# A change to a kernel

A Trainium2 kernel in raw Bass. Each change is traced through the code before it is run; then its result is given, and at the end why.

## The inputs

The reference program's inputs, by name, type and shape:

~~~text
x: float32 [625, 768]
src: int32 [10000]
dst: int32 [10000]
edge_type_4: int32 [10000]
L0_gnn_W1: float32 [4, 768, 768]
L0_gnn_root1: float32 [768, 768]
L0_gnn_b1: float32 [768]
L0_gnn_W2: float32 [4, 768, 768]
L0_gnn_root2: float32 [768, 768]
L0_gnn_b2: float32 [768]
L0_gnn_W3: float32 [4, 768, 768]
L0_gnn_root3: float32 [768, 768]
L0_gnn_b3: float32 [768]
L1_gnn_W1: float32 [768, 768]
L1_gnn_b1: float32 [768]
L1_gnn_W2: float32 [768, 768]
L1_gnn_b2: float32 [768]
L2_gnn_W1: float32 [768, 1024]
L2_gnn_a_src1: float32 [4, 256]
L2_gnn_a_dst1: float32 [4, 256]
L2_gnn_b1: float32 [1024]
L2_gnn_g1: float32 [1024]
L2_gnn_be1: float32 [1024]
L2_gnn_Wr1: float32 [768, 1024]
L2_gnn_br1: float32 [1024]
L2_gnn_W2: float32 [1024, 768]
L2_gnn_a_src2: float32 [1, 768]
L2_gnn_a_dst2: float32 [1, 768]
L2_gnn_b2: float32 [768]
L2_gnn_g2: float32 [768]
L2_gnn_be2: float32 [768]
L2_gnn_Wr2: float32 [1024, 768]
L2_gnn_br2: float32 [768]
L3_gnn_W1: float32 [768, 768]
L3_gnn_a_src1: float32 [8, 96]
L3_gnn_a_dst1: float32 [8, 96]
L3_gnn_b1: float32 [768]
L3_gnn_W2: float32 [768, 768]
L3_gnn_a_src2: float32 [1, 768]
L3_gnn_a_dst2: float32 [1, 768]
L3_gnn_b2: float32 [768]
~~~

## The kernel

This version passes the check below. Parts that the changes do not touch are left out, as marked.

~~~python
from contextlib import ExitStack
import concourse.bass as bass
from concourse import mybir
F32 = mybir.dt.float32
F32R = mybir.dt.float32r
BF16 = mybir.dt.bfloat16
FP16 = mybir.dt.float16
I32 = mybir.dt.int32
I16 = mybir.dt.int16
ALU = mybir.AluOpType
ACT = mybir.ActivationFunctionType
AX = mybir.AxisListType
N = 625
D = 768
E = 10000
BP = 125
NB = N // BP
KC = D // 128
# ... lines 19 to 34 left out
HID = 1024
HEADS2, C2 = 4, 256
HEADS3, C3 = 8, 96
# ... lines 38 to 45 left out
PIECES = [(0, 384), (384, 384)]
K8 = HID // 128
# ... lines 48 to 56 left out
WPITCH = HW + 2 * HEADS3
BASE_L1 = RLAYERS * L0_CHUNKS
BASE_L2 = BASE_L1 + 2 * gemm_chunks(KC, PIECES)
BASE_L2B = BASE_L2 + 2 * gemm_chunks(KC, PIECES1)
BASE_L3 = BASE_L2B + 2 * gemm_chunks(K8, PIECES)
NCHUNKS = BASE_L3 + 2 * gemm_chunks(KC, PIECES)
# ... lines 63 to 65 left out
class Attention:
    def __init__(self, before, heads, c, k, pieces, residual, chunk, loops, events, kept):
# ... lines 68 to 84 left out
        self.head0 = g.head0 + g.heads if g else 0
# ... lines 86 to 88 left out
        if residual:
            first = list(range(NB)) if g is None else [2, 0, 1, 3, 4]
# ... lines 91 to 107 left out
        self.out_banks = 2 if self.by_head else 3 if residual else 4
        self.p_ring, self.g_ring = 4, 2
        self.source0 = (0 if g.index == 0 else g.source0 + len(g.tiles)) if g else 0
    def free_count(self, i):
        last = [j for j in range(i) if self.banks[j] == self.banks[i]]
        return self.gemm0 + last[-1] + 1 if last else 0
    def parts_of_tile(self, j):
        return self.part0 + max(i for i, p in enumerate(self.parts) if p[1] == j) + 1
    def parts_of_turn(self, v):
        return self.part0 + max(i for i, p in enumerate(self.parts) if p[0] == v) + 1
    def blocks_of_turn(self, v):
        return self.tile0 * NB + min(4 * (v + 1), len(self.tiles) * NB)
    def turns_within(self, tiles):
        return self.turns if tiles == len(self.tiles) else tiles * NB // 4
    def pair_bank(self, h):
        return 5 if self.residual else 4 if self.by_head else 2
# ... lines 124 to 134 stand in the diff
A_ROWS = (("L2_gnn_a_src1", "L2_gnn_a_dst1"), ("L2_gnn_a_src2", "L2_gnn_a_dst2"),
          ("L3_gnn_a_src1", "L3_gnn_a_dst1"), ("L3_gnn_a_src2", "L3_gnn_a_dst2"))
PRE_RING = 4
def score_chunks():
    return [(i, p, k) for i, q in enumerate(LAYERS) for p in range(len(q.pieces)) for k in range(q.k)]
def score_slots():
    halves = [(1, 0, i) for i in range(H_UNITS)] + [(1, 1, i) for i in range(2 * NB, H_UNITS)]
    halves += [(2, 0, i) for i in range(1, H_UNITS)]
    chunks, table = list(range(len(PRE))), {}
    for at in halves:
        if chunks:
            n = 2 if PRE[chunks[0]][0] in (1, 3) else 1
            table[at], chunks = chunks[:n], chunks[n:]
    assert not chunks
    return table
PRE = score_chunks()
PRE_SLOTS = score_slots()
class Memory:
    def __init__(self, nc):
# ... lines 154 to 164 left out
        ah = xn + D * NB * 4
# ... lines 166 to 177 left out
        self.xn = at("x_nat", [128, NB, D], F32, xn)
# ... lines 179 to 185 left out
        self.bias0 = at("rgcn_bias", [128, RLAYERS, D], F32, bias)
# ... lines 187 to 238 left out
        self.before = at("strictly_before", [128, BP], BF16, tail + 3072)
# ... lines 240 to 256 left out
        self.xres = at("x_residual", [128, NB, D], F32, ah)
# ... lines 258 to 264 left out
        self.bias1 = at("gcn_bias", [128, 2, D], F32, bias)
        self.counts_f = at("counts_wide", [128, 2, N], F32, bias)
        self.al_neg2 = at("al_src_slope_negative", [128, NB, HEADS3], F32, bias + 5056)
# ... lines 268 to 278 left out
        self.par = [at("par0", [128, HID], F32, h), at("par1", [128, HID], F32, tail),
                    None, at("par3", [128, HID], F32, x + 40000)]
        self.dest0 = [at("dest_even", [128, HID], F32, ah + 56416 + 25024), self.par[3]]
        self.par0b = at("par0b", [128, D], F32, h + 3072)
        self.xh8 = at("x8T_hi", [128, K8, N], F32R, x)
        self.xl8 = at("x8T_lo", [128, K8, N], F32R, x + 20000)
        cols = small + 512
        self.al = at("al", [128, NB, 2 * HEADS3], F32, ah + 99008)
        (self.al_src2, self.al_max) = (at(n, [128, NB, HEADS3], F32, ah + 99008 + 320 + 160 * i) for i, n in enumerate(
            ("al_src_slope", "al_max")))
        self.row12 = at("row_steep_flat", [128, 2, NB, HEADS3], F32, bias + 8832)
        self.al_parts = at("al_parts", [128, NB * 2 * HEADS3], F32R, bias + 8832)
        self.row_sel = at("row_select", [128, HEADS3], F32R, bias + 9152)
        self.al_sum = at("al_sum", [128, NB, HEADS3], F32, ah + 99008 + 640)
        self.row1, self.row2 = self.row12[:, 0, :, :], self.row12[:, 1, :, :]
        self.al_steep = at("al_src_steep", [128, NB, HEADS3], F32, ah + 56416 + 23840)
# ... lines 295 to 304 left out
        self.pre_part = at("score_parts", [128, K8, 2], F32, ah + 15360 + 9216)
# ... lines 306 to 309 left out
def program(nc, x, src, dst, etype, weights, rgcn_bias, gcn_bias, vec, out):
    ctx = ExitStack()
    with ctx:
        nc.disable_value_cache = True
        mem = Memory(nc)
        ps = ctx.enter_context(nc.psum_tensor("psum", [128, 8 * 512], F32))
        def sem(name):
            return ctx.enter_context(nc.semaphore(name))
# ... lines 318 to 370 left out
        xT_lo_ready = sem("xT_lo_ready")
# ... lines 372 to 384 left out
        res_biased = sem("res_biased")
# ... lines 386 to 393 left out
        UNITS = 2 * NB
        T_L1 = UNITS * (1 + RLAYERS)
# ... lines 396 to 443 left out
                for t in range(GROUP):
                    out.append(("tile", s, t))
                    if (s, t) in WEIGHTS_AFTER:
                        out.append(("weights",) + WEIGHTS_AFTER[s, t])
                    if (s, t) in COPY_AFTER:
                        out.append(("copy",) + COPY_AFTER[s, t])
                    if t in ROOTS_AFTER[s]:
                        out.append(("root",) + roots.pop(0))
                    if s and t >= 14 and t % 5 == 4 and (t - 14) // 5 < NB:
                        out.append(("odd", s - 1, (t - 14) // 5))
                out.append(("sweep", s))
                if s < SWEEPS - 1:
                    out.append(("root",) + roots.pop(0))
            return out
        plan = adjacency_plan()
        block = ctx.enter_context(nc.Block())
        gemm_done = sem("gemm_done")
        gemm_read = sem("gemm_read")
        params_loaded = sem("params_loaded")
        b2_loaded = sem("b2_loaded")
        pre_loaded = [sem(f"pre_loaded{i}") for i in range(PRE_RING)]
        pre_rows_loaded = [sem(f"pre_rows_loaded{i}") for i in range(2)]
        pre_used = sem("pre_used")
        pre_sums = sem("pre_sums")
        sums_moved = sem("sums_moved")
        wa_ready = sem("wa_ready")
        al_split = sem("al_split")
        al_copied = sem("al_copied")
        al_turned = sem("al_turned")
        al_ready = sem("al_ready")
        row_sent = sem("row_sent")
        row_kept = sem("row_kept")
        max_done = sem("max_done")
        cols_ready = sem("cols_ready")
        flat_sent = sem("flat_sent")
        flat_kept = sem("flat_kept")
        pair_sent = sem("pair_sent")
        tile_scored = sem("tile_scored")
        tile_exp = sem("tile_exp")
        tile_ready = sem("tile_ready")
# ... lines 484 to 506 left out
        T_Q = [T_L1 + (1 + i) * UNITS for i in range(4)]
# ... lines 508 to 526 left out
        def made_by_vector(q, h, k):
            return scored(q, h, k) - LATE * (h if q is Q2 else HEADS3 if q is Q3 else 0)
        def made_late(h, k):
            return LATE * h + k - (NB - LATE) + 1
# ... lines 531 to 539 left out
        def turned_part(q, v, first, last):
            return bank(q.turn_banks[v % len(q.turn_banks)], (first - 4 * v) * BP, (last - 4 * v) * BP)
        def blocks(t):
            return t.rearrange("p (c n) -> p c n", c=NB)
        def head_out(h):
            return ps[0:BP, h % 2 * 512:h % 2 * 512 + NB * Q2.w].rearrange("p (m w) -> p m w", m=NB)
        def bias_strip(h):
            return mem.par[1][0:BP, h * C3:(h + 1) * C3].rearrange("p (a c) -> p a c", a=1).to_broadcast([BP, NB, C3])
        def strip(h):
            return mem.resid[0:BP, :, h * C3:(h + 1) * C3]
        def unit_bank(q, u):
            a, width = q.units[u]
            return bank(q.out_bank(u), 0, width)
        def dest0(b):
            return mem.dest0[b % 2][0:BP, :]
        X8_BANKS = [4, 3] * 3 + [5, 6, 7, 4]
        EXPS_AHEAD = [(), range(NB), (), range(2)]
# ... lines 557 to 563 stand in the diff
            return mem.br1[0][0:BP, a:a + width] if a < HW else mem.br1[1][0:BP, a - HW:a - HW + width]
        def feat(q, m, h0=0, h1=None):
            v = mem.feat[0:BP, 0:NB * q.heads * q.w].rearrange("p (m h w) -> p m h w", m=NB, h=q.heads)
            return v[:, m, h0:q.heads if h1 is None else h1, 0:q.c]
        def feat_flat(q, m, a, e):
            v = mem.feat[0:BP, 0:NB * q.heads * q.w].rearrange("p (m n) -> p m n", m=NB)
            return v[:, m, a:e]
        def features_of(q, piece):
            a, width = piece
            h, out = a // q.c, []
            while h * q.c < a + width:
                p, e = max(a, h * q.c), min(a + width, (h + 1) * q.c)
                out.append((h, p - h * q.c, e - h * q.c, p - a))
                h += 1
            return out
        def masks_at(layer, n):
# ... lines 580 to 593 left out
        def _(sp):
            for i, v in enumerate((src, dst, etype)):
                sp.dma_start(mem.edges_i[0:BP, i, :], v.rearrange("(p t) -> p t", t=ET)).then_inc(edges_loaded, 16)
            sp.dma_start(mem.xn[0:BP, :, :], x.rearrange("(m p) d -> p m d", p=BP)).then_inc(x_loaded, 16)
            sp.dma_start(mem.bias0[0:BP, :, :].rearrange("p l d -> p (l d)"),
                         rgcn_bias.rearrange("(a l) d -> a (l d)", a=1).to_broadcast([BP, RLAYERS * D])
# ... lines 600 to 611 left out
            for m in range(NB):
                sp.dma_start(mem.xres[0:BP, m, :], x.rearrange("(m p) d -> p m d", p=BP)[:, m, :]).then_inc(res_loaded, 16)
# ... lines 614 to 619 left out
            sp.dma_start(mem.bias1[0:BP, :, :].rearrange("p l d -> p (l d)"),
                         gcn_bias.rearrange("(a l) d -> a (l d)", a=1).to_broadcast([BP, 2 * D])
# ... lines 622 to 628 left out
            for m in range(NB - 1):
                sp.wait_ge(normed[5], m + 1)
                sp.dma_start(o[:, m, :], mem.xres[0:BP, m, :]).then_inc(stored, 16)
            sp.wait_ge(half_normed, 1)
            sp.dma_start(o[:, NB - 1, HW:D], mem.xres[0:BP, NB - 1, HW:D]).then_inc(stored, 16)
            sp.wait_ge(stored, 16 * (NB + 1))
        @block.gpsimd
        def _(pool):
# ... lines 637 to 742 left out
            def q0_gain(b):
                pool.wait_ge(normed[2], b + 1)
                nc.gpsimd.tensor_tensor(dest0(b), dest0(b), mem.par[1][0:BP, :], ALU.mult).then_inc(gained, 1)
# ... lines 746 to 753 left out
            pool.wait_ge(params_loaded, 16 * 3)
# ... lines 755 to 769 left out
            def skip_row(m):
                x = mem.xres[0:BP, m, :]
                nc.gpsimd.tensor_tensor(x, x, mem.par[3][0:BP, 0:D], ALU.add).then_inc(rows_added, 1)
            def q1_residual(m):
                r = mem.resid[0:BP, m, 0:D]
                pool.wait_ge(gemm_read, Q1.gemm0 + NB * (len(Q1.pieces) + 1) + m + 1)
                nc.gpsimd.tensor_tensor(r, r, mem.xres[0:BP, m, :], ALU.add).then_inc(bias_added, 1)
            def q1_gain(b):
                pool.wait_ge(normed[3], b + 1)
                nc.gpsimd.tensor_tensor(mem.xres[0:BP, b, :], mem.xres[0:BP, b, :], mem.par[0][0:BP, 0:D], ALU.mult
                                        ).then_inc(gained, 1)
            split_to(Q1.chunk + 24)
            pool.wait_ge(params_loaded, 16 * 7)
            nc.gpsimd.tensor_tensor(mem.par[3][0:BP, 0:D], mem.par[3][0:BP, 0:D], mem.par0b[0:BP, :], ALU.add
                                    ).then_inc(rows_added, 1)
            pool.wait_ge(rows_added, 1)
            for m in range(NB):
                skip_row(m)
            split_to(Q1.end)
            pool.wait_ge(rows_added, 1 + NB)
            for b in range(NB):
                if b == NB - 1:
                    split_to(Q1.end + 3)
                q1_residual(b)
                if b:
                    q1_gain(b - 1)
            split_to(Q1.end + 7)
            q1_gain(NB - 1)
            split_to(Q2.end + 8)
            pool.wait_ge(params_loaded, 16 * 8)
            pool.wait_ge(tile_ready, made_by_vector(Q1, 0, NB - 1))
            late_counts = [mem.counts_f[0:BP, 0, :], mem.counts_f[0:BP, 1, :], mem.par0b[0:BP, 0:N]]
# ... lines 802 to 809 stand in the diff
                    nc.gpsimd.tensor_tensor(t, t, counts, ALU.mult).then_inc(late_ready, 1)
            def unit_bias(h):
                pool.wait_ge(part_read, Q2.unit0 + h + 1)
                nc.gpsimd.tensor_tensor(strip(h), strip(h), bias_strip(h), ALU.add).then_inc(elu_in, 1)
            def unit_sum(h):
                e, t = mem.elu[0:BP, h % 2, :, :], strip(h)
                pool.wait_ge(elu_out, h + 1)
                nc.gpsimd.tensor_scalar(e, e, 1.0, -1.0, ALU.min, ALU.add).then_inc(elu_low, 1)
# ... lines 818 to 836 stand in the diff
                for i in range(2):
                    act.wait_ge(turned, u0 + (2 * m + i + 1))
                    u = unit(k, m, i)
                    nc.scalar.activation(unit_out(dst_hi, u), unit_in(turn_bank(2 * m + i, banks), u), func
                                         ).then_inc(xT_hi_ready, 1)
            act.wait_ge(consts_ready, 1)
            for r in range(NREL):
                ins = nc.scalar.activation(mem.cnt[:, r, NB - 1, :], mem.iota[:, :], ACT.Copy, scale=0.0)
            ins.then_inc(counts_cleared, 1)
            def read_bank(m):
                nc.scalar.activation(mem.packed[0:BP, m, 0:512], bank(m), ACT.Copy).then_inc(sweep_read, 1)
            def read_tails(s):
                act.wait_ge(sweep_done, s + 1)
                act.wait_ge(decoded, s * PER_SWEEP)
                nc.scalar.activation(mem.packed[0:BP, 0:4, 512:NC],
                                     bank(5).rearrange("p (m n) -> p m n", m=4)[:, :, 0:TAIL], ACT.Copy
# ... lines 853 to 885 left out
            def sources(tiles):
                act.wait_ge(negatives_ready, 1)
                at = MADE_BY_ACT.index(tiles[0])
                for i, (s, t) in enumerate(tiles):
# ... lines 890 to 894 left out
                for i, (s, t) in enumerate(tiles):
# ... lines 896 to 961 left out
            pre_order = list(PRE_SLOTS)
            def load_chunk(c):
# ... lines 964 to 966 left out
                if k == 0:
                    if n >= 2:
                        ends = [x for x, o in enumerate(PRE) if o[2] == LAYERS[o[0]].k - 1]
# ... lines 970 to 983 left out
            for m in range(NB):
                turn_hi(UNITS, KC, mem.xh, ACT.Relu, m, FIRST_BANKS)
            for l in range(1, RLAYERS):
# ... lines 987 to 997 left out
                if l < RLAYERS - 1:
                    for m in range(NB):
                        turn_hi(l * UNITS + UNITS, KC, mem.xh, ACT.Relu, m, WIDE_BANKS)
# ... lines 1001 to 1016 left out
            def x_res(m):
                return mem.xres[0:BP, m, :]
            in_steps((std(0), 0), (norm(0, x_nat, x_res), 1), (hi(T_L1 - UNITS, KC, mem.xh, banks=WIDE_BANKS), 2))
# ... lines 1020 to 1028 left out
            for layer in range(2):
                for n in range(2 * NB):
                    gcn_hi(layer, n)
                if layer == 0:
                    for p in range(UNITS):
                        turn_hi_g(p)
            def load_row(name, row, width):
                act.dma_start(row[0:BP, 0:width],
                              vec[name].rearrange("(a n) -> a n", a=1).to_broadcast([BP, width])
                              ).then_inc(params_loaded, 16)
# ... lines 1039 to 1050 left out
            def keep_flat(q, h):
                if apart(q, h):
                    act.wait_ge(flat_sent, h)
                else:
                    act.wait_ge(pair_sent, q.head0 + h - HEADS2 + 1)
# ... lines 1056 to 1060 left out
            def source_below(h, k):
                t = source_tile(Q2, h, k)
                act.wait_ge(tile_scored, scored(Q2, h, k))
                nc.scalar.activation(t, t, ACT.Relu, bias=mem.al_neg2[0:BP, k, h:h + 1], scale=-1.0).then_inc(below_zero, 1)
            def source_exp_below(h, k):
                t = source_tile(Q2, h, k)
                act.wait_ge(below_zero, made_late(h, k))
                nc.scalar.activation(t, t, ACT.Exp, scale=-1.0).then_inc(tile_exp, 1)
# ... lines 1069 to 1079 left out
            def feature_product(q, loads={}):
                n = len(q.pieces)
                for g, bank_ in enumerate(q.banks[0:NB * n]):
                    piece, m = g // NB, g % NB
                    if m == 0 and piece:
                        split_hi(q.chunk + (piece + 1) * q.k + 8)
                    elif g == NB - 1:
                        split_hi(q.chunk + WRING)
                    act.wait_ge(gemm_done, q.gemm0 + g + 1)
                    if g < NB:
                        ins = nc.scalar.activation(mem.al[0:BP, m, 0:2 * q.heads], bank(bank_, HW, HW + 2 * q.heads), ACT.Copy)
                        if g == NB - 1:
                            ins.then_inc(al_ready, 1)
                    a, width = q.pieces[piece % n]
                    b = bank(bank_, 0, width)
                    if a % q.c == 0 and width % q.c == 0:
                        ins = nc.scalar.activation(feat(q, m, a // q.c, (a + width) // q.c),
                                                   b.rearrange("p (h c) -> p h c", c=q.c), ACT.Copy)
                    else:
                        for h, p, e, off in features_of(q, (a, width)):
                            ins = nc.scalar.activation(feat_flat(q, m, h * q.w + p, h * q.w + e),
                                                       b[:, off:off + e - p], ACT.Copy)
                    ins.then_inc(gemm_read, 1)
                    if g == NB - 1:
                        act.wait_ge(al_turned, q.index + 1)
                        w, a = 2 * q.heads, row_col(q)
                        nc.scalar.activation(mem.al_T[0:w, 0:4 * BP], ps[0:w, a:a + 4 * BP], ACT.Copy)
                        nc.scalar.activation(mem.al_T[0:w, 4 * BP:N], ps[0:w, a + 512:a + 512 + BP], ACT.Copy).then_inc(al_copied, 1)
                        if q.index:
                            split_hi(q.chunk + q.k + 10)
                            if not q.by_head:
                                keep_flat(q, 0)
                            for k in EXPS_AHEAD[q.index]:
                                source_exp(q, 0, k)
                        else:
                            split_hi(q.chunk + q.k + 8)
                    elif piece == 1 and q is Q2 and m == 2:
                        keep_flat(q, 0)
                    elif piece == 1 and q is Q3 and m < NB - len(EXPS_AHEAD[3]):
                        source_exp(q, 0, len(EXPS_AHEAD[3]) + m)
                    if g in loads:
                        load_row(*loads[g])
                    if m == NB - 1:
                        for step, h in q.kept_after.get(piece, ()):
                            split_hi(q.chunk + q.k + step + 7)
                            keep_row(h)
# ... lines 1126 to 1149 left out
            par = mem.par
            act.wait_ge(out_done, OUT_L1 + NB)
            act.wait_ge(sums_moved, 1)
            for args in (("L2_gnn_b1", par[0], HID), ("L2_gnn_g1", par[1], HID)):
                load_row(*args)
            in_steps((std(1), 0), (hi(T_Q[0], KC, mem.xh), 1), (norm(1, x_nat, x_res), 0))
            split_hi(Q0.chunk + KC + 4)
            act.wait_ge(counts_kept, 1)
            def load_part(name, row, a, width, done):
                act.dma_start(row[0:BP, 0:width],
                              vec[name][a:a + width].rearrange("(a n) -> a n", a=1).to_broadcast([BP, width])
                              ).then_inc(done, 16)
            load_part("L2_gnn_br1", mem.br1[0], 0, HW, params_loaded)
            feature_product(Q0)
            split_hi(Q0.chunk + 26)
            act.wait_ge(max_done, HEADS2 * NB)
            load_part("L2_gnn_br1", mem.br1[1], HW, HID - HW, br1_loaded)
# ... lines 1167 to 1173 left out
            load_row("L2_gnn_be1", par[0], HID)
# ... lines 1175 to 1179 left out
            for j in range(4 * NB + 7):
# ... lines 1181 to 1191 left out
                if j - 1 in X8_AT:
                    turn_hi_unit(T_Q[1], K8, mem.xh8, X8_AT[j - 1], X8_BANKS)
# ... lines 1194 to 1196 left out
            load_part("L2_gnn_b2", par[1], 0, D, b2_loaded)
            split_hi(Q0.end + AHEAD)
            feature_product(Q1, {NB - 1: ("L2_gnn_br2", par[3], D), NB + 1: ("L2_gnn_be2", mem.par0b, D),
                                 NB + 3: ("L2_gnn_g2", par[0], D)})
            def q1_read(b, half):
# ... lines 1202 to 1204 left out
                out_scaled(Q1, 2 * b + half, mem.xres[0:BP, b, a:a + HW])
            split_hi(Q1.chunk + 25)
            for i in range(NB + 1):
                residual_read(Q1, i)
            for s in range(NB + 2):
                if s + 1 < NB:
                    residual_read(Q1, NB + s + 1)
                if s == NB - 1:
                    split_hi(Q1.end + 7)
                if s < NB:
                    q1_read(s, 0)
                elif s == NB:
                    split_hi(Q1.end + AHEAD)
                if 0 <= s - 2 < NB:
                    turn_hi(T_Q[2], KC, mem.xh, ACT.Copy, s - 2)
                if 0 <= s - 1 < NB:
                    std(4)(s - 1)
                    norm(4, x_res, x_res)(s - 1)
                if s < NB:
                    q1_read(s, 1)
                    std(3)(s)
# ... lines 1226 to 1230 stand in the diff
                if h < LAST:
                    act.wait_ge(elu_in, h + 1)
                else:
                    act.wait_ge(last_biased, 1)
                if h >= 2:
                    act.wait_ge(layer_ready, NB + h - 1)
                nc.scalar.activation(mem.elu[0:BP, h % 2, :, :], strip(h), ACT.Exp).then_inc(elu_out, 1)
                if h < LAST:
                    nc.scalar.activation(strip(h), strip(h), ACT.Relu).then_inc(elu_pos, 1)
            def turn_hi_x3(n):
                m, i = X3_UNITS[n]
                u = unit(KC, m, i)
                act.wait_ge(turned, T_Q[3] + n + 1)
                nc.scalar.activation(unit_out(mem.xh, u), unit_in(X3_BANKS[n], u), ACT.Copy).then_inc(xT_hi_ready, 1)
            def head_read(h):
                act.wait_ge(z_ready, len(Q0.units) + NB + h + 1)
                for m in range(NB):
                    ins = nc.scalar.activation(strip(h)[:, m, :], head_out(h)[:, m, 0:C3], ACT.Copy,
                                               scale=mem.z[0:BP, m, h % 2:h % 2 + 1])
                ins.then_inc(part_read, 1)
            def head_exps(h):
# ... lines 1252 to 1258 stand in the diff
            head_exps(0)
            for h in range(HEADS3):
                if h == LAST:
                    for n in range(NB):
                        turn_hi_x3(n)
                if h:
                    head_read(h - 1)
                if h + 1 < HEADS3:
                    keep_flat(Q2, h + 1)
                    head_exps(h + 1)
                if h:
                    elu_exp(h - 1)
                split_hi(min(chunks_split[0] + 3, Q2.end + AHEAD))
# ... lines 1272 to 1278 stand in the diff
                norm(5, x_nat, x_res)(s)
            std(5)(NB - 1)
            norm(5, lambda m: x_nat(m)[:, 0:HW], lambda m: x_res(m)[:, 0:HW])(NB - 1)
            act.wait_ge(normed[5], NB)
            act.dma_start(out.rearrange("(m p) d -> p m d", p=BP)[:, NB - 1, 0:HW], mem.xres[0:BP, NB - 1, 0:HW]
                          ).then_inc(stored, 16)
        @block.vector
        def _(dve):
            steps = [0]
            def link(ins):
                steps[0] += 1
                ins.then_inc(vchain, 1)
                dve.wait_ge(vchain, steps[0])
            def turn_lo(u0, k, dst_hi, dst_lo, relu, m, banks=RING_BANKS):
                for i in range(2):
                    dve.wait_ge(xT_hi_ready, u0 + (2 * m + i + 1))
# ... lines 1295 to 1301 left out
                    ins.then_inc(xT_lo_ready, 1)
            dve.wait_ge(edges_loaded, 48)
            for i, t in enumerate((mem.src_f, mem.dst_f, mem.typ_f)):
# ... lines 1305 to 1343 left out
            def fill(b):
# ... lines 1345 to 1355 left out
                for k, data in enumerate((mem.key_h, mem.code_h)):
# ... lines 1357 to 1509 left out
            def x_nat(m, a=0, e=D):
                return mem.xn[0:BP, m, a:e]
            def x_res(m, a=0, e=D):
                return mem.xres[0:BP, m, a:e]
# ... lines 1514 to 1575 left out
            def weight_sum(raw, row, out):
# ... lines 1577 to 1580 left out
                return nc.vector.tensor_tensor_reduce(
                    out=mem.pre_out[:, n % 2, 0:raw.shape[-1]], in0=raw, in1=row, scale=1.0, scalar=0.0,
# ... lines 1583 to 1701 left out
            for m in range(NB):
                lo(UNITS, relu=True, banks=FIRST_BANKS)(m)
            dve.wait_ge(xT_lo_ready, 2 * UNITS)
            extra_columns()
            for l in range(1, RLAYERS):
# ... lines 1707 to 1712 left out
                if l < RLAYERS - 1:
                    in_steps((lambda m: root_sum(l, 1, m), 0),
                             (lo(l * UNITS + UNITS, relu=True, banks=WIDE_BANKS), 1))
                    dve.wait_ge(xT_lo_ready, (l + 2) * UNITS)
# ... lines 1717 to 1722 left out
            in_steps((rgcn_out, 0), (shift(0), 1), (lo(T_L1 - UNITS, banks=WIDE_BANKS), 2))
            dve.wait_ge(xT_lo_ready, T_L1)
# ... lines 1725 to 1728 left out
            def masks(n):
# ... lines 1730 to 1734 left out
                row = bank(7, 0, e - a)
                nc.vector.tensor_scalar(mem.mask_loop[0:BP, m, a:e], row, 0.0, NEG, ALU.is_equal, ALU.mult)
                ins = nc.vector.tensor_scalar(mem.mask_plain[0:BP, m, a:e], row, 0.0, NEG, ALU.is_equal, ALU.mult)
                if a <= m * BP < e:
                    link(ins)
                    link(nc.vector.tensor_tensor(mem.diag[0:BP, :], row[:, m * BP - a:m * BP - a + BP],
# ... lines 1741 to 1759 left out
            def turn_lo_g(p):
                dve.wait_ge(xT_hi_ready, T_L1 + p + 1)
                u = unit(KC, *G_UNITS[p])
                nc.vector.scalar_tensor_tensor(unit_out(mem.xl, u), unit_in(G_BANKS[p], u), 0.0,
                                               unit_out(mem.xh, u).bitcast(F32), ALU.max, ALU.subtract
                                               ).then_inc(xT_lo_ready, 1)
            for layer in range(2):
                for n in range(NB):
                    gcn_h_lo(layer, n)
                for m in range(NB):
                    gcn_h_lo(layer, NB + m)
                    n = gcn_sums(layer, 0, m, mem.bias1[0:BP, layer, 0:HW])
                    if layer:
                        dve.wait_ge(out_read, n)
                        res_first_half(m, mem.bias1[0:BP, 1, HW:D])
                if layer == 0:
                    for m in range(NB):
                        gcn_sums(0, 1, m, mem.bias1[0:BP, 0, HW:D])
                        for p in G_BEHIND[m]:
                            turn_lo_g(p)
                    turn_lo_g(UNITS - 1)
                    dve.wait_ge(xT_lo_ready, T_L1 + UNITS)
# ... lines 1782 to 1787 left out
            in_steps((gcn_out, 0), (shift(1), 0), (lo(T_Q[0]), 1))
# ... lines 1789 to 1813 left out
            def largest(q, h, m):
# ... lines 1815 to 1817 left out
                elif m == 0:
                    dve.wait_ge(row_sent, q.head0 + h + 1)
                done = (q.head0 + h) * NB + m
# ... lines 1821 to 1827 left out
            def columns(q, h):
                dve.wait_ge(max_done, (q.head0 + h + 1) * NB)
# ... lines 1830 to 1834 left out
                ins.then_inc(cols_ready, 1)
            parts_made = {q.index: 0 for q in LAYERS}
            def probs(q, tiles):
                cnt = mem.cnt_loop if q.loops else mem.ctot
                end = [i for i, part in enumerate(q.parts) if part[0] < q.turns_within(tiles)][-1] + 1
# ... lines 1840 to 1854 left out
            def score(q, h, k):
                if k == 0:
                    dve.wait_ge(pair_sent, q.head0 + h - HEADS2 + 1)
                    dve.wait_ge(flat_kept, q.head0 + h - HEADS2 + 1)
# ... lines 1859 to 1863 left out
            def finish(q, h, k):
                cnt, t = mem.cnt_loop if q.loops else mem.ctot, source_tile(q, h, k)
                dve.wait_ge(tile_exp, scored(q, h, k))
                nc.vector.scalar_tensor_tensor(t, t, 1.0, cnt[0:BP, k, 0:N], ALU.min, ALU.mult).then_inc(tile_ready, 1)
# ... lines 1868 to 1878 left out
            def lo_unit(u0, k, dst_hi, dst_lo, n, banks):
                dve.wait_ge(xT_hi_ready, u0 + n + 1)
                u = unit(k, n // 2, n % 2)
                nc.vector.tensor_tensor(unit_out(dst_lo, u), unit_in(turn_bank(n, banks), u), unit_out(dst_hi, u).bitcast(F32),
                                        ALU.subtract).then_inc(xT_lo_ready, 1)
# ... lines 1884 to 1886 left out
            def q0_out(b):
                t, r = dest0(b), mem.resid[0:BP, b, :]
                dve.wait_ge(gained, b + 1)
                dve.wait_ge(params_loaded, 16 * 4)
                link(nc.vector.tensor_tensor(t, t, mem.par[0][0:BP, :], ALU.add))
                dve.wait_ge(bias_added, 11 + b)
                nc.vector.scalar_tensor_tensor(r, t, 0.0, r, ALU.max, ALU.add).then_inc(layer_ready, 1)
            def steep_or_flat(q, j):
                h, b = q.tiles[j]
                dve.wait_ge(cols_ready, h + 1)
# ... lines 1897 to 1901 left out
            def q0_feature_bias(p):
                dve.wait_ge(gemm_read, Q0.gemm0 + NB * (p + 1))
                f = mem.feat[0:BP, 0:NB * Q0.heads * Q0.w].rearrange("p (m n) -> p m n", m=NB)
                for h, u, v, off in features_of(Q0, Q0.pieces[p]):
                    t = f[:, :, h * Q0.w + u:h * Q0.w + v]
                    b = mem.par[0][0:BP, h * C2 + u:h * C2 + v].rearrange("p (a c) -> p a c", a=1).to_broadcast([BP, NB, v - u])
                    nc.vector.tensor_tensor(t, t, b, ALU.add).then_inc(feat_biased, 1)
            def q1_feature_bias(m):
                dve.wait_ge(gemm_read, Q1.gemm0 + NB * len(Q1.pieces))
                f = feat_flat(Q1, m, 0, D)
                nc.vector.tensor_tensor(f, f, mem.par[1][0:BP, 0:D], ALU.add).then_inc(feat_biased, 1)
            scores_begin(Q0)
            dve.wait_ge(params_loaded, 16 * 3)
# ... lines 1915 to 1922 left out
            for j in range(4 * NB + 7):
# ... lines 1924 to 1943 left out
                if j - 1 in X8_AT:
                    lo_unit(T_Q[1], K8, mem.xh8, mem.xl8, X8_AT[j - 1], X8_BANKS)
            def q1_stat(b, half):
                dve.wait_ge(part_read, Q1.unit0 + 2 * b + half + 1)
                a = 0 if half else HW
                return stat(b, 1 - half, x_res(b, a, a + HW))
            def q1_out(b):
                t = x_res(b)
                dve.wait_ge(gained, NB + b + 1)
                link(nc.vector.tensor_tensor(t, t, mem.resid[0:BP, b, 0:D], ALU.add))
                stat(b, 0, x_res(b, 0, HW))
                link(stat(b, 1, x_res(b, HW, D)))
                var(4, b)
            scores_begin(Q1)
            scores_of(Q1, 0)
            for step in (score, finish):
                for k in range(NB):
                    step(Q1, 0, k)
# ... lines 1962 to 1964 left out
            for s in range(NB + 2):
                if s < NB:
                    dve.wait_ge(part_done, Q1.unit0 + 2 * s + 1)
                    inverse(mem.z[0:BP, s, 0:1], bank(Q1.out_bank(2 * s), HW, HW + 1), False).then_inc(z_ready, 1)
                    q1_stat(s, 0)
                if 0 <= s - 2 < NB:
                    turn_lo(T_Q[2], KC, mem.xh, mem.xl, False, s - 2)
# ... lines 1972 to 1982 left out
                inverse(mem.z[0:BP, :, h % 2], head_out(h)[:, :, C3], True).then_inc(z_ready, 1)
            def last_head():
                e, t, z = mem.elu[0:BP, LAST % 2, :, :], strip(LAST), mem.z[0:BP, :, LAST % 2:LAST % 2 + 1]
                dve.wait_ge(part_done, Q2.unit0 + HEADS3)
                link(inverse(mem.z[0:BP, :, LAST % 2], head_out(LAST)[:, :, C3], True))
                link(nc.vector.tensor_tensor(t, head_out(LAST)[:, :, 0:C3], z.to_broadcast([BP, NB, C3]), ALU.mult))
                nc.vector.tensor_tensor(t, t, bias_strip(LAST), ALU.add).then_inc(last_biased, 1)
                dve.wait_ge(elu_out, HEADS3)
                link(nc.vector.tensor_scalar(e, e, 1.0, -1.0, ALU.min, ALU.add))
                nc.vector.scalar_tensor_tensor(t, t, 0.0, e, ALU.max, ALU.add).then_inc(last_ready, 1)
            def turn_lo_x3(n):
                m, i = X3_UNITS[n]
                u = unit(KC, m, i)
                dve.wait_ge(xT_hi_ready, T_Q[3] + n + 1)
                nc.vector.tensor_tensor(unit_out(mem.xl, u), unit_in(X3_BANKS[n], u), unit_out(mem.xh, u).bitcast(F32),
                                        ALU.subtract).then_inc(xT_lo_ready, 1)
# ... lines 1999 to 2007 stand in the diff
            head_scores(0)
# ... lines 2009 to 2016 stand in the diff
                    head_scores(h + 1)
            for n in range(NB):
                turn_lo_x3(n)
            last_head()
            for n in range(NB, 2 * NB):
                turn_lo_x3(n)
            dve.sem_inc(part_read, 1)
            def last_half(b, half):
                dve.wait_ge(part_done, Q3.unit0 + 2 * b + half + 1)
                a = 0 if half else HW
                t = mem.xn[0:BP, b, a:a + HW]
                dve.wait_ge(res_biased, b + 1)
                link(nc.vector.scalar_tensor_tensor(t, bank(Q3.out_bank(2 * b + half), 0, HW), mem.z[0:BP, b, 0:1],
                                                    x_res(b, a, a + HW), ALU.mult, ALU.add))
                dve.sem_inc(part_read, 1)
                return stat(b, 1 - half, t)
            scores_begin(Q3)
            scores_of(Q3, 0)
            for k in range(NB):
                score(Q3, 0, k)
                if k:
                    finish(Q3, 0, k - 1)
            finish(Q3, 0, NB - 1)
            for s in range(NB):
                dve.wait_ge(part_done, Q3.unit0 + 2 * s + 1)
                link(inverse(mem.z[0:BP, s, 0:1], bank(Q3.out_bank(2 * s), HW, HW + 1), True))
# ... lines 2043 to 2050 left out
        def _(pe):
            def of(t):
                return lambda m, c: t[0:BP, m, c * 128:(c + 1) * 128]
            def turn(k, column, u0, m, banks=RING_BANKS):
                for i in range(2):
                    q = 2 * m + i
                    used = [p for p in range(q) if turn_bank(p, banks) == turn_bank(q, banks)]
                    if used:
                        pe.wait_ge(xT_lo_ready, u0 + used[-1] + 1)
                    b = turn_bank(q, banks) * 512
                    for j, (c, _) in enumerate(unit(k, m, i)):
# ... lines 2062 to 2078 left out
            def aggregate(counts, s, slot, i, after_gemm, free=None, width=HW):
                pe.wait_ge(h_lo_ready, i + 1)
                p = span(s)
                for m in range(NB):
                    if s == 0 and free is not None:
                        pe.wait_ge(out_read, free + m + 1)
                    o, a = bank(m, 0, width), counts[0:p, s, nodes(m)]
# ... lines 2086 to 2092 left out
            def over_piece(counts, r, a, e):
                for s in range(NB):
                    ins = nc.tensor.matmul(ps[0:BX, 7 * 512:7 * 512 + e - a], mem.pick[0:BP, s, 0:BX],
                                           counts(s)[:, a:e], start=(s == 0), stop=(s == NB - 1))
                ins.then_inc(over_done, 1)
            def gcn_sum(layer, f, m):
                if m == 0:
                    pe.wait_ge(h_lo_ready, H_L1 + layer * 2 * NB + (f + 1) * NB)
                    if layer == 0 and f == 0:
                        pe.wait_ge(xT_lo_ready, T_L1)
# ... lines 2103 to 2167 left out
            def begin_first():
# ... lines 2169 to 2171 left out
                pe.wait_ge(xT_lo_ready, UNITS)
# ... lines 2173 to 2176 left out
            def begin_sweep(s):
                for i, b in enumerate((5, 6, 0, 1, 2, 3, 4)):
# ... lines 2179 to 2221 left out
            def over(n, counts, a, e):
# ... lines 2223 to 2226 left out
                over_piece(counts, n, a, e)
# ... lines 2228 to 2256 left out
            def product(l, f, i):
# ... lines 2258 to 2260 left out
                if l == 1 and f == 0 and i < 2:
                    pe.wait_ge(xT_lo_ready, UNITS + 2 * (i + 1))
# ... lines 2263 to 2267 left out
            def agg(l, f, i):
# ... lines 2269 to 2276 left out
                if l and f == 0 and i == 0:
                    pe.wait_ge(xT_lo_ready, (l + 1) * UNITS)
# ... lines 2279 to 2306 left out
            def turn_out(l):
                def stage(m):
                    pe.wait_ge(root_read, (l - 1) * 2 * NB + NB + m + 1)
                    turn(KC, of(mem.xn), l * UNITS + UNITS, m, WIDE_BANKS)
                    if m == NB - 2:
                        pe.wait_ge(xT_lo_ready, l * UNITS + UNITS + 2)
                        product(l + 1, 0, 0)
                return stage
            def turn_normed(n, u0, banks=RING_BANKS):
                def stage(m):
                    pe.wait_ge(normed[n], m + 1)
                    turn(KC, of(mem.xres), u0, m, banks)
                return stage
            def gcn_product(layer, f, s):
# ... lines 2321 to 2324 left out
                elif layer == 0 and n == 2:
                    pe.wait_ge(xT_lo_ready, T_L1 - UNITS + 7)
                elif layer == 0:
                    pe.wait_ge(root_read, (RLAYERS - 1) * 2 * NB - 1 + n)
                if layer == 0 and f == 0:
                    pe.wait_ge(xT_lo_ready, T_L1 - UNITS + 2 * (s + 1))
                elif f == 0:
                    pe.wait_ge(xT_lo_ready, T_L1 + max(G_UNITS.index((s, 0)), G_UNITS.index((s, 1))) + 1)
# ... lines 2333 to 2340 left out
            for m in range(NB):
                pe.wait_ge(out_read, OUT_L - NB + (NB if m == 3 else m + 1))
                turn(KC, of(mem.xn), UNITS, m, FIRST_BANKS)
# ... lines 2344 to 2350 left out
            def turn_first(m):
                if m >= NB - 2:
                    gcn_product(0, 0, m - (NB - 2))
                turn_normed(0, T_L1 - UNITS, WIDE_BANKS)(m)
# ... lines 2355 to 2366 left out
            def gcn_turn(p):
# ... lines 2368 to 2370 left out
                if used:
                    pe.wait_ge(xT_lo_ready, T_L1 + used[-1] + 1)
# ... lines 2373 to 2375 left out
                for j, (c, _) in enumerate(unit(KC, m, i)):
# ... lines 2377 to 2382 left out
            for layer in range(2):
                for s in range(NB):
                    if layer or s >= 2:
                        gcn_step(layer, 0, s)
                    if layer and s == 0:
                        gcn_turn(UNITS - 1)
# ... lines 2389 to 2397 left out
            def first_piece(q, xh, xl, u0, m):
                pe.wait_ge(xT_lo_ready, u0 + (NB + m + 1 if q.index == 3 else 2 * (m + 1)))
# ... lines 2400 to 2450 left out
            def send_row(q, h):
                if h == 0:
                    pe.wait_ge(al_copied, q.index + 1)
                else:
                    pe.wait_ge(max_done, (q.head0 + h) * NB)
                w = 2 * q.heads
                for p, e, a, z in score_pieces(row_col(q)):
                    one, row = mem.row_sel[0:w, h:h + 1], mem.al_T[0:w, a:z]
                    if (z - a) % 2:
                        one, row = one.bitcast(F32), row.bitcast(F32)
                    ins = nc.tensor.matmul(ps[0:BP, p:e], one.to_broadcast([w, BP]), row, start=True, stop=True)
                ins.then_inc(row_sent, 1)
            def send_columns(q, h):
                pe.wait_ge(cols_ready, q.head0 + h + 1)
# ... lines 2465 to 2468 left out
                for i in (1, 0):
                    for m in range(NB):
                        row = mem.row12[0:BP, i, m, h:h + 1]
                        ins = nc.tensor.matmul(pair_row(q, h, i)[:, m, 0:BP], row.to_broadcast([BP, BP]),
# ... lines 2473 to 2533 left out
            def sum_head(h, first, end):
# ... lines 2535 to 2538 left out
                for k in range(first, end):
                    if k >= NB - LATE:
# ... lines 2541 to 2552 left out
            def turn_x3(n):
# ... lines 2554 to 2557 left out
                else:
                    pe.wait_ge(layer_ready, NB + 4)
                    pe.wait_ge(max_done, (Q2.head0 + HEADS3) * NB)
# ... lines 2561 to 2563 left out
                if used:
                    pe.wait_ge(xT_lo_ready, T_Q[3] + used[-1] + 1)
                b = X3_BANKS[n] * 512
                for j, (c, _) in enumerate(unit(KC, m, i)):
                    ins = nc.tensor.transpose(ps[:, b + j * BP:b + (j + 1) * BP], of(mem.resid)(m, c), mem.ident[0:BP, 0:BP])
                ins.then_inc(turned, 1)
            def chunks_and_scores(q, xh, xl):
                def events(p):
                    for what, h in q.events.get(p, ()):
                        if what == "scores":
                            turn_scores(q)
                        elif what == "row":
# ... lines 2576 to 2590 left out
            def turn_unit(column, u0, n, k, banks):
                used = [p for p in range(n) if turn_bank(p, banks) == turn_bank(n, banks)]
                if used:
                    pe.wait_ge(xT_lo_ready, u0 + used[-1] + 1)
                b = turn_bank(n, banks) * 512
                for j, (c, _) in enumerate(unit(k, n // 2, n % 2)):
                    ins = nc.tensor.transpose(ps[:, b + j * BP:b + (j + 1) * BP], column(n // 2, c), mem.ident[0:BP, 0:BP])
                ins.then_inc(turned, 1)
            def q0_begin(m):
                first_piece(Q0, mem.xh, mem.xl, T_Q[0], m)
            turn_q0 = turn_normed(1, T_Q[0])
# ... lines 2602 to 2611 left out
            def turn_x8(n):
# ... lines 2613 to 2615 left out
                turn_unit(of(mem.resid), T_Q[1], n, K8, X8_BANKS)
# ... lines 2617 to 2628 left out
            def q1_first(m):
                first_piece(Q1, mem.xh8, mem.xl8, T_Q[1], m)
# ... lines 2631 to 2639 left out
            chunks_and_scores(Q1, mem.xh8, mem.xl8)
            def turn_x2(m):
                if m == 0:
                    pe.wait_ge(tile_scored, scored(Q1, 0, NB - 1))
                turn_normed(4, T_Q[2])(m)
            def q2_first(m):
                first_piece(Q2, mem.xh, mem.xl, T_Q[2], m)
            for i in range(NB + 1):
                residual_unit(Q1, mem.xh8, mem.xl8, i)
            for b in range(NB):
                if b + 1 < NB:
                    residual_unit(Q1, mem.xh8, mem.xl8, NB + b + 1)
                sum_tile(Q1, b, (lambda: turn_x2(b - 2)) if b >= 2 else None)
# ... lines 2653 to 2660 left out
            for h in range(HEADS3):
# ... lines 2662 to 2664 left out
                if h + 3 < HEADS3:
# ... lines 2666 to 2669 left out
            def q3_half(i, m):
                width = HW + 2 * Q3.heads
                o = bank(Q3.banks[m], 0, width)
                pe.wait_ge(xT_lo_ready, T_Q[3] + i * NB + m + 1)
                if i == 0 and m == 0:
                    pe.wait_ge(wa_ready, Q3.index + 1)
# ... lines 2676 to 2678 left out
                for j in range(i * (KC // 2), (i + 1) * (KC // 2)):
                    if m == 0:
                        pe.wait_ge(w_lo_ready, Q3.chunk + j + 1)
                    slot = (Q3.chunk + j) % WRING
# ... lines 2683 to 2695 left out
            chunks_and_scores(Q3, mem.xh, mem.xl)
            for j in range(NB):
                sum_tile(Q3, j)
# ... lines 2699 to 2708 left out
def weight_stream(i):
    import numpy as np
    chunks = []
    for layer in "123":
        w, root = i["L0_gnn_W" + layer], i["L0_gnn_root" + layer]
        rel = [w[r] for r in range(NREL)]
        if layer == "1":
            chunks += lay_chunks([(root, PIECES)])
        for piece in PIECES:
            for m in rel if layer == "1" else rel + [root]:
                chunks += lay_chunks([(m, [piece])])
    for n in ("L1_gnn_W1", "L1_gnn_W2"):
        chunks += lay_chunks([(i[n], PIECES)])
    for n in ("L2_gnn_W1", "L2_gnn_Wr1"):
        chunks += lay_chunks([(i[n], PIECES1)])
    for n in ("L2_gnn_W2", "L2_gnn_Wr2"):
        chunks += lay_chunks([(i[n], PIECES)])
    for n in ("L3_gnn_W1", "L3_gnn_W2"):
        chunks += lay_chunks([(i[n], PIECES)])
    return np.ascontiguousarray(np.stack(chunks))
VECTORS = ["L2_gnn_a_src1", "L2_gnn_a_dst1", "L2_gnn_b1", "L2_gnn_g1", "L2_gnn_be1", "L2_gnn_br1",
           "L2_gnn_a_src2", "L2_gnn_a_dst2", "L2_gnn_b2", "L2_gnn_g2", "L2_gnn_be2", "L2_gnn_br2",
           "L3_gnn_a_src1", "L3_gnn_a_dst1", "L3_gnn_b1", "L3_gnn_a_src2", "L3_gnn_a_dst2", "L3_gnn_b2"]
def kernel(**inputs):
# ... lines 2733 to 2748 left out
    out = nc.dram_tensor("out_dram", (N, D), F32, kind="ExternalOutput").ap()
# ... lines 2750 to 2752 left out
~~~

## The check

Each version is built for the chip and then run in the instruction-level simulator with its race detector on. The run must end, and the outputs must be finite and agree with the reference within bounds. A version can fail by a data race, a semaphore race, a deadlock, NaN or inf, wrong values, a read of memory that it has not written, or a refusal by the build. The simulator fills memory that was never written with NaN and refuses most reads of bytes that still belong to an earlier tile.

## Change 1, to the kernel above

~~~diff
--- before.py
+++ after.py
@@ -124,11 +124,12 @@
     def out_bank(self, u):
         return u % self.out_banks
 PAIR_EVENTS = {3: (("scores", 0),), 6: (("row", 0),), 16: (("send", 0),)}
+LONG_EVENTS = {3: (("scores", 0),), 6: (("row", 0),), 22: (("send", 0),)}
 HEAD_EVENTS = {2: (("scores", 0),), 5: (("row", 0),), 14: (("row", 1),), 23: (("row", 2),), 26: (("send", 0),)}
 Q0 = Attention(None, HEADS2, C2, KC, PIECES1, True, BASE_L2, True,
                {4: (("scores", 0),), 10: (("row", 0),), 20: (("row", 1),), 35: (("row", 2),), 50: (("row", 3),)},
                {0: ((1, 0), (4, 1)), 1: ((7, 2), (10, 3))})
-Q1 = Attention(Q0, 1, D, K8, PIECES, True, BASE_L2B, True, PAIR_EVENTS, {})
+Q1 = Attention(Q0, 1, D, K8, PIECES, True, BASE_L2B, True, LONG_EVENTS, {})
 Q2 = Attention(Q1, HEADS3, C3, KC, PIECES, False, BASE_L3, False, HEAD_EVENTS, {})
 Q3 = Attention(Q2, 1, D, KC, PIECES, False, BASE_L3 + 2 * KC, False, PAIR_EVENTS, {})
 LAYERS = (Q0, Q1, Q2, Q3)
@@ -461,6 +462,7 @@
         gemm_read = sem("gemm_read")
         params_loaded = sem("params_loaded")
         b2_loaded = sem("b2_loaded")
+        last_bias_loaded = sem("last_bias_loaded")
         pre_loaded = [sem(f"pre_loaded{i}") for i in range(PRE_RING)]
         pre_rows_loaded = [sem(f"pre_rows_loaded{i}") for i in range(2)]
         pre_used = sem("pre_used")
@@ -557,7 +559,7 @@
         X3_UNITS = [(m, i) for i in range(2) for m in range(NB)]
         X3_BANKS = [2, 3, 4, 5, 6, 7, 5, 6, 7, 5]
         LAST = HEADS3 - 1
-        LATE = 3
+        LATE, COLUMNS_AT, FINISH_AT = 3, 2, 2
         Q0_BESIDE = {0: (4,), 1: (5,), 2: (6,), 3: (7,), 4: (8,), 5: (9,), 6: (10,), 7: (11,), 8: (12,), 10: (13,), 12: (14,)}
         X8_AT = {13: 0, 14: 1, 15: 2, 16: 3, 17: 4, 18: 5, 20: 6, 21: 7, 24: 8, 25: 9}
         def br1_row(a, width):
@@ -802,8 +804,13 @@
             for i, t in enumerate(late_counts):
                 nc.gpsimd.tensor_copy(t, mem.ctot[0:BP, NB - LATE + i, 0:N]).then_inc(rows_added, 1)
             pool.wait_ge(rows_added, 1 + NB + LATE)
-            def late_products(h):
-                for i, counts in enumerate(late_counts):
+            pool.wait_ge(last_bias_loaded, 16)
+            pool.wait_ge(xT_lo_ready, T_Q[2] + UNITS)
+            for m in range(NB):
+                r = mem.xres[0:BP, m, :]
+                nc.gpsimd.tensor_tensor(r, r, mem.par[0][0:BP, 0:D], ALU.add).then_inc(res_biased, 1)
+            def late_products(h, a, e):
+                for i, counts in list(enumerate(late_counts))[a:e]:
                     k = NB - LATE + i
                     t = source_tile(Q2, h, k)
                     pool.wait_ge(tile_exp, scored(Q2, h, k))
@@ -818,19 +825,15 @@
                 pool.wait_ge(elu_low, h + 1)
                 pool.wait_ge(elu_pos, h + 1)
                 nc.gpsimd.tensor_tensor(t, t, e, ALU.add).then_inc(layer_ready, 1)
-            late_products(0)
+            late_products(0, 0, LATE)
             for h in range(LAST):
-                late_products(h + 1)
-                unit_bias(h)
+                late_products(h + 1, 0, 1)
                 if h:
                     unit_sum(h - 1)
+                late_products(h + 1, 1, LATE)
+                unit_bias(h)
             unit_sum(LAST - 1)
             split_to(NCHUNKS)
-            pool.wait_ge(params_loaded, 16 * 9)
-            pool.wait_ge(cols_ready, Q3.head0 + 1)
-            for m in range(NB):
-                r = mem.xres[0:BP, m, :]
-                nc.gpsimd.tensor_tensor(r, r, mem.par[1][0:BP, 0:D], ALU.add).then_inc(res_biased, 1)
         @block.scalar
         def _(act):
             def turn_hi(u0, k, dst_hi, func, m, banks=RING_BANKS):
@@ -1225,6 +1228,7 @@
                     std(3)(s)
                     norm(3, x_res, x_res)(s)
             load_row("L3_gnn_b1", par[1], D)
+            load_part("L3_gnn_b2", par[0], 0, D, last_bias_loaded)
             split_hi(Q1.end + AHEAD)
             feature_product(Q2)
             def elu_exp(h):
@@ -1252,7 +1256,9 @@
                 for k in range(NB - LATE):
                     source_exp(Q2, h, k)
                 source_below(h, NB - LATE)
-                for k in range(NB - LATE, NB):
+                source_exp_below(h, NB - LATE)
+                source_below(h, NB - LATE + 1)
+                for k in range(NB - LATE + 1, NB):
                     if k + 1 < NB:
                         source_below(h, k + 1)
                     source_exp_below(h, k)
@@ -1272,7 +1278,6 @@
             elu_exp(LAST)
             for n in range(NB, 2 * NB):
                 turn_hi_x3(n)
-            load_row("L3_gnn_b2", par[1], D)
             feature_product(Q3)
             for s in range(NB - 1):
                 std(5)(s)
@@ -1999,9 +2004,12 @@
             scores_begin(Q2)
             def head_scores(h):
                 for k in range(NB):
-                    if k == NB - 1 and h + 2 < HEADS3:
+                    if k == COLUMNS_AT and h + 2 < HEADS3:
                         columns(Q2, h + 2)
                     score(Q2, h, k)
+                    if k == FINISH_AT:
+                        for i in range(NB - LATE):
+                            finish(Q2, h, i)
             scores_of(Q2, 0)
             scores_of(Q2, 1)
             maxima(Q2, 2)
@@ -2009,8 +2017,6 @@
             for h in range(HEADS3):
                 if h:
                     head_z(h - 1)
-                for k in range(NB - LATE):
-                    finish(Q2, h, k)
                 if h + 3 < HEADS3:
                     maxima(Q2, h + 3)
                 if h + 1 < HEADS3:
~~~

### Trace

1. The diff, hunk by hunk.
 - `LONG_EVENTS`: Q1's "send" event moves from 16 to 22.
 - `last_bias_loaded`: new semaphore.
 - `COLUMNS_AT, FINISH_AT = 2, 2`: constants.
 - Pool: the `xres` bias loop moves from after Q2 to before `late_products(0, 0, LATE)`. It reads `par[0]`, not `par[1]`, and waits on `last_bias_loaded` and `xT_lo_ready`.
 - Pool: `late_products` takes a range, and `unit_sum(h-1)` now sits between its parts, before `unit_bias(h)`.
 - Act: `L3_gnn_b2` is loaded into `par[0]` before Q2; the old load into `par[1]` goes.
 - Act: `head_exps` reorders below/exp for k = 2, 3.
 - DVE: `columns(h+2)` moves from k = 4 to k = 2. `finish(h, 0..1)` moves inside `head_scores`, after `score(h, 2)`.

2. Event 22. Does Q1 reach it? Q2's printed events run to 26 with k = 6 and Q0's to 50, so the index is finer than a chunk. A second piece with 5 node tiles gives 6*5 = 30 for Q2, and for Q1 8*5 = 40, which exceeds 22. That reading is inferred, since the body of `chunks_and_scores` is left out.
 Can the later send starve Act? At g = 4 Act increments `gemm_read`, runs `split_hi(q.chunk + q.k + 10)`, i.e. through offset 17, then blocks in `keep_flat(q, 0)`. Q1's second piece uses offsets 8 to 15, all split by then. Tensor work up to event 22 has its weights, and first-piece banks were released before the block. No cycle appears here.

3. New load. Is `par[0]` free? It held `L2_gnn_g2`, read by Pool `q1_gain(b)`, which increments `gained`. DVE `q1_out(b)` waits for `gained >= NB+b+1` and ends in `var(4, b)`. Act runs `std(4)(4)` and `norm(4)(4)` at s = 5, before `load_part`. The bodies of `std` and `norm` are left out, but they consume that variance. The old reads precede the DMA.
 Bytes: `par0` starts at h, and D*4 = 3072 bytes end at h+3072, where `par0b` begins. The late counts in `par0b` are not touched. Other views at h are left out of the listing.

4. Semaphore counts. `params_loaded`: b1, g1, br1 = 3; be1 = 4; br2, be2, g2 = 7; b1 of L3 = 8. The ninth increment is removed together with its printed wait `16 * 9`. The new DMA has its own semaphore and waits for 16, as the Trainium skill (DMA: Bandwidth & Descriptors) asks: only the full 16 says that all data landed, and in-flight DMAs should not share a count.

5. Early bias on `xres`. Do readers of the unbiased rows remain? PE transposes `mem.xres` for T_Q[2]; Act and DVE follow, and `xT_lo_ready` reaches `T_Q[2] + UNITS` only after the last low half. That value is monotone and is incremented by DVE alone. The norm(4) write precedes the transpose, so it is ordered too. The next printed reader is `last_half`, which waits for `res_biased >= b+1`. The removed `cols_ready` wait is not needed by these accesses. Operands are SBUF fp32, legal on GpSimd.
 Could Pool stall a partner? The two waits need only Act's loop end and DVE's last `turn_lo`, both ahead of Q2's scores. Neither needs a later Pool instruction.

6. `head_exps`. NB-LATE = 2. Order: exp 0, exp 1, below 2, exp_below 2, below 3, then k = 3: below 4, exp_below 3; k = 4: exp_below 4. `made_late(0, 2)` = 1, (0, 3) = 2, (0, 4) = 3: each wait follows its increment. `tile_exp` still counts in k order 0 to 4.

7. DVE `finish` inside `head_scores`. For head 0: score 0, 1, columns 2, score 2, finish 0, 1, score 3, 4. Finish waits for exp 0 and 1, which need only scores 0 and 1. Middle trip h = 3 runs `head_scores(4)`: Act's `head_exps(4)` follows `head_read(2)`, which needs `head_z(2)`, already issued by DVE in that trip. Act's preceding `elu_exp(1)` needs `unit_bias(1)`, which follows late products of head 2. No back edge. Last: `head_scores(7)` at h = 6 waits on Act's trip 6, ahead of `elu_exp(5)`. `tile_ready` counts keep their order.

8. `columns(h+2)` earlier. `maxima(2)` precedes `head_scores(0)`, and `maxima(h+3)` precedes `head_scores(h+1)`, so `max_done` is met. Could it overwrite columns that score(h, 2..4) reads? Printed buffers (`row12`, `al_neg2`) have a head axis of 8 and are indexed by h. The body of `columns` is left out.

9. Did an old order go with `finish`? Formerly `tile_ready(h, 0)` implied `score(h, 4)` done with the pair banks; now it implies only score 2. A writer into those banks ordered solely by `tile_ready` would collide. Products with k >= 2 use late tiles, and each `late_products` waits for `tile_exp(h, k)`, hence for its score. So a complete `sum_head(7)` before `turn_x3(2)`, which writes bank 4, would order it. The waits of `send_columns` and the placing of `turn_x3` are in left-out lines; nothing printed shows a gap.

10. Pool order. h = 0: late(1, 2), late(1, 3..4), bias 0. h = 3: late(4, 2), sum 2, late(4, 3..4), bias 3. h = 6: late(7, 2), sum 5, late(7, 3..4), bias 6, then sum 6. `unit_sum(2)` waits for `elu_out >= 3`, from Act's `elu_exp(2)` in trip 3, after `head_exps(4)`. That needs scores of head 4 and `elu_in >= 3` from bias 2, already issued. Its `layer_ready >= NB+1` came from sum 0. Scores of head 4 might need tiles freed by head 2's sum, whose late products are done. `late_ready` keeps ascending order, so PE waits hold their meaning.

11. Weighing. No certain fault was met. The riskiest visible new access is the early in-place bias on `xres`, closed by `pool.wait_ge(xT_lo_ready, T_Q[2] + UNITS)`. The largest remaining doubt is a pair-bank overwrite after the earlier `finish`, a possible data race that rests on unprinted lines. The forecast is a pass.

Verdict before the run: it passes the check (chance of passing: 64 in 100).

### Result

The version passed the check. It also gave the right result on a Trainium2 chip.

## Why change 1 passed

A near version failed with a semaphore race:

~~~text
SemaphoreRace: Pool (I-1052) waits for semaphore $202 params_loaded >= 128, which can be met by Activation (I-2820) (incremented it to 128) and also by Activation (I-2860) (incremented it to 144): on hardware the wait may pass after either.
~~~

From that version to this one:

~~~diff
--- before.py
+++ after.py
@@ -463,4 +463,5 @@
         params_loaded = sem("params_loaded")
         b2_loaded = sem("b2_loaded")
+        last_bias_loaded = sem("last_bias_loaded")
         pre_loaded = [sem(f"pre_loaded{i}") for i in range(PRE_RING)]
         pre_rows_loaded = [sem(f"pre_rows_loaded{i}") for i in range(2)]
@@ -804,5 +805,5 @@
                 nc.gpsimd.tensor_copy(t, mem.ctot[0:BP, NB - LATE + i, 0:N]).then_inc(rows_added, 1)
             pool.wait_ge(rows_added, 1 + NB + LATE)
-            pool.wait_ge(params_loaded, 16 * 9)
+            pool.wait_ge(last_bias_loaded, 16)
             pool.wait_ge(xT_lo_ready, T_Q[2] + UNITS)
             for m in range(NB):
@@ -1228,6 +1229,7 @@
                     norm(3, x_res, x_res)(s)
             load_row("L3_gnn_b1", par[1], D)
+            load_part("L3_gnn_b2", par[0], 0, D, last_bias_loaded)
             split_hi(Q1.end + AHEAD)
-            feature_product(Q2, {NB - 1: ("L3_gnn_b2", par[0], D)})
+            feature_product(Q2)
             def elu_exp(h):
                 if h < LAST:
~~~

The easiest place to break was the count that the moved bias load increments. Pool waits `pool.wait_ge(params_loaded, 16 * 8)`, that is 128, before it copies the late counts. The printed loads give b1, g1, br1 = 3, be1 = 4, br2, be2, g2 = 7, and `load_row("L3_gnn_b1", par[1], D)` = 8, so 128 is meant to stand for that eighth load.

The near version issued `L3_gnn_b2` through `feature_product(Q2, {NB - 1: ...})` on the same semaphore. The message names the pair: Activation increments to 128 and to 144, and Pool's wait for 128 can be met by either. No wait holds the ninth load behind Pool's wait or behind the increments that this wait counts.

Here `load_part("L3_gnn_b2", par[0], 0, D, last_bias_loaded)` takes the ninth increment off that count, and Pool waits `last_bias_loaded` for 16. In the kernel before the change, the ninth load followed `elu_exp(LAST)`, whose inputs come through Pool work issued after the wait for 128.

The rule comes from the message. The Trainium skill's DMA page supports it: two DMAs in flight on one semaphore can fill a count early. The near version was not run on a chip.

The trace in hindsight. The forecast was right. Step 4 decided it: it counted eight remaining `params_loaded` increments and noted that the ninth load has its own semaphore waiting for 16. It did not test Pool's wait for 128 against a ninth increment, which is the near version's fault, and step 11 named the `xres` bias as riskiest instead.



Step 2 inferred the event index from left-out code; steps 3, 8 and 9 touched left-out bodies or waits. The passing run settles, for the simulator's checks, the doubts about event 22, other views at h, `columns` and the pair banks. The chip run adds a right result there, not proof of every order.

To carry over. When a DMA load is moved earlier on a shared semaphore, check every wait for a smaller count on it: unless the new increment is ordered after that wait or after the increments that the wait counts, it can meet the wait, and a separate semaphore removes the ambiguity.
